# A change to a kernel

A Trainium2 kernel in raw Bass. Each change is traced through the code before it is run; then its result is given, and at the end why.

## The inputs

The reference program's inputs, by name, type and shape:

~~~text
L0_attn_inputs_embeds: float32 [8, 256, 128]
L0_attn_Wqkv: float32 [12, 384, 128]
L0_attn_bqkv: float32 [12, 384]
L0_attn_Wproj: float32 [12, 128, 128]
L0_attn_bproj: float32 [12, 128]
L0_ffn_q_w: float32 [128, 128]
L0_ffn_k_w: float32 [128, 128]
L0_ffn_v_w: float32 [128, 128]
L0_ffn_out_w: float32 [128, 128]
L0_ffn_gate_w: float32 [128, 128]
L0_ffn_gate_b: float32 [128]
L0_ffn_scale_w: float32 [16, 8]
L0_ffn_n1_g: float32 [128]
L0_ffn_n1_b: float32 [128]
L0_ffn_n2_g: float32 [128]
L0_ffn_n2_b: float32 [128]
L0_ffn_moe_gate_w: float32 [128, 8]
L0_ffn_moe_gate_b: float32 [8]
L0_ffn_w1: float32 [8, 128, 256]
L0_ffn_b1: float32 [8, 256]
L0_ffn_ln_g: float32 [8, 256]
L0_ffn_ln_b: float32 [8, 256]
L0_ffn_w2: float32 [8, 256, 128]
L0_ffn_b2: float32 [8, 128]
L0_ffn_res_scale: float32 [8]
~~~

## The kernel

This version passes the check below. Parts that the changes do not touch are left out, as marked.

~~~python
import numpy as np
import concourse.bass as bass
from concourse import mybir
from concourse.alu_op_type import AluOpType as ALU
from contextlib import ExitStack
fp32 = mybir.dt.float32
bf16 = mybir.dt.bfloat16
u32 = mybir.dt.uint32
ACT = mybir.ActivationFunctionType
AX = mybir.AxisListType
P = 128
B, T, C = 8, 256, 128
TT = T // P
NT = B * TT
L = 12
H = 16
HD = C // H
E, F = 8, 256
FC = F // P
GB = 4
Q4 = 4
# ... lines 22 to 27 stand in the diff
WCOLS = CQB
BQ = C + B
def build(nc, x_d, lw_d, lb_d, fw, consts, out_d):
    ctx = ExitStack()
    with ctx:
        def sb(name, shape, dt=fp32):
            return ctx.enter_context(nc.sbuf_tensor(name, shape, dt))
        def sem(name):
            return ctx.enter_context(nc.semaphore(name))
        X = sb("X", [P, B, TT, C])
# ... lines 38 to 44 left out
        IDN = sb("IDN", [P, P])
# ... lines 46 to 72 left out
        VT = sb("VT", [P, NT + TT, H, HD])
        VS = sb("VS", [P, NSLOT, TT, H, QW])
        PT = sb("PT", [P, 4, 2, T])
        STK = sb("STK", [P, 2, NSLOT, H, T], bf16)
        QS, KS = STK[:, 0], STK[:, 1]
        TH = sb("TH", [P, NT, P])
        X2 = sb("X2", [P, NT, C])
# ... lines 80 to 82 left out
        RC = sb("RC", [P, 2, H])
# ... lines 84 to 88 left out
        ROWS = sb("ROWS", [P, 4, C])
        MG = sb("MG", [P, E])
        ER = sb("ER", [P, 3, E])
        NH = sb("NH", [P, NT])
        ST = sb("ST", [P, NT, 6])
        MV = sb("MV", [P, NT, 2])
        VE = sb("VE", [P, NT])
# ... lines 96 to 105 stand in the diff
        B1F = TH[0:3].rearrange("p n c -> p (n c)")
        B2F = X2[0:3, 0:E].rearrange("p n c -> p (n c)")
        B1P = sb("B1P", [P, E * F], bf16)
# ... lines 109 to 128 stand in the diff
        def batches(ap):
            return ap.rearrange("p (b c) -> p b c", b=GB)
        s_const = sem("const_loaded")
        s_x = sem("x_loaded")
        s_w = [sem(f"layer_weights_loaded_{u}") for u in range(2)]
        s_zero = sem("pool_constants_set")
# ... lines 135 to 170 left out
        s_mv = sem("mean_variance_ready")
        s_ve = sem("variance_plus_eps_ready")
        s_rs = sem("rstd_ready")
# ... lines 174 to 189 left out
        s_stk = [sem(f"stack_loaded_{u}") for u in range(NSLOT)]
# ... lines 191 to 201 left out
        s_vs = sem("batch_values_ready")
# ... lines 203 to 218 left out
        s_xn = sem("x2_normalised")
        s_xg = sem("x2_scaled")
        s_x2 = sem("x2_ready")
        s_x2t = sem("x2_transposed")
        s_x2c = sem("x2t_copied")
        s_lg = sem("logits_done")
# ... lines 225 to 247 stand in the diff
        XN = X[:].rearrange("p b t c -> p (b t) c")
        cols = lambda i: slice(4 * P * i, 4 * P * (i + 1))
        flat = lambda ap: ap.rearrange("p a c -> p (a c)")
        XTF = XT[:].rearrange("p b t -> p (b t)")
        SROW = 3 * QW
        KEXP, KMAX = SROW + 3, 2 * QW + HD
        @block.sync
        def _(sp):
            sp.dma_start(AVG[:], consts["avg"]).then_inc(s_const, 16)
            for i in range(4):
                sp.dma_start(X[:, 2 * i:2 * i + 2], x_d[2 * i:2 * i + 2].rearrange("b (p t) c -> p b t c", t=TT)).then_inc(s_x, 16)
            sp.dma_start(IDN[:], consts["ident"]).then_inc(s_const, 16)
            sp.dma_start(MASK[:], consts["mask"]).then_inc(s_const, 16)
            sp.dma_start(DIAG[:], consts["diag"]).then_inc(s_const, 16)
            sp.dma_start(B1F, fw["b1"].broadcast_to([3, E * F])).then_inc(s_eb, 16)
            sp.dma_start(ALF[:], consts["alf"]).then_inc(s_eb, 16)
            sp.dma_start(B2F, fw["b2"].broadcast_to([3, E * C])).then_inc(s_ebp, 16)
# ... lines 265 to 270 stand in the diff
                    sp.dma_start(WL[:, u, 0:WCOLS], lw_d[bass.ds(2 * i + u + 2, 1)].rearrange("l p c -> p (l c)")).then_inc(s_w[u], 16)
                    sp.dma_start(BR[:, u, :], lb_d[bass.ds(2 * i + u + 2, 1), :].broadcast_to([B, 2 * C])).then_inc(s_w[u], 16)
            for n, w in QW_.items():
                sp.dma_start(w[:], fw[n]).then_inc(s_wf, 16)
            sp.dma_start(SWC[:], fw["swc"]).then_inc(s_wf, 16)
            sp.dma_start(EM[:], consts["em"]).then_inc(s_wf, 16)
            sp.dma_start(GBH[:, 0:1], fw["gb"]).then_inc(s_we, 16)
            sp.dma_start(ROWS[:], fw["rows"].broadcast_to([P, 4 * C]).rearrange("p (r c) -> p r c", r=4)).then_inc(s_we, 16)
            sp.dma_start(ER[:], fw["er"].broadcast_to([P, 3 * E]).rearrange("p (r c) -> p r c", r=3)).then_inc(s_we, 16)
            sp.dma_start(MG[:], fw["mg"]).then_inc(s_we, 16)
            sp.dma_start(W1[:], fw["w1"]).then_inc(s_we, 16)
            sp.dma_start(W2[:], fw["w2"]).then_inc(s_we, 16)
            sp.dma_start(LNW[:], fw["lnw"]).then_inc(s_we, 16)
# ... lines 284 to 292 left out
            def load_stack(n, slot):
# ... lines 294 to 296 left out
                row = 0
                for part, times in ((0, 3), (1, 2), (2, 1)):
                    for _ in range(times):
                        sp.dma_start(QS[HD * row:HD * (row + 1), slot], q[part]).then_inc(s_stk[slot], 16)
                        row += 1
                row = 0
                for parts in (3, 2, 1):
                    sp.dma_start(KS[HD * row:HD * (row + parts), slot], k[0:HD * parts]).then_inc(s_stk[slot], 16)
# ... lines 305 to 317 left out
            def sp_step(i, c, last):
                b = NSLOT * i + c
                if not last and c > 0:
                    sp.wait_ge(s_qk, 16 * b)
                    load_stack(b + 2, (c + 2) % NSLOT)
                if not last:
                    for half in range(2):
                        load_shift(b + 1, (c + 1) % NSLOT, half)
            sp_step(0, 0, False)
# ... lines 327 to 332 stand in the diff
                             ACC[:, 4 * i:4 * i + 4].rearrange("p (b t) c -> p b t c", t=TT)).then_inc(s_out, 16)
            sp.wait_ge(s_out, 64)
# ... lines 335 to 340 stand in the diff
            nc.gpsimd.tensor_copy(RT[:], IDN[:].unsqueeze(1).broadcast_to([P, B, C])).then_inc(s_zero, 1)
            nc.gpsimd.tensor_copy(IA[:, 1], IDN[:].unsqueeze(1).broadcast_to([P, B, C])).then_inc(s_zero, 1)
            with pool.Fori(0, L) as l:
                pool.wait_ge(s_kv, l + 1)
                nc.gpsimd.tensor_tensor(V8[0:B], KV[0:B, C:].unsqueeze(1).broadcast_to([B, B, C]),
# ... lines 346 to 357 stand in the diff
                t = slice(4 * i, 4 * i + 4)
                pool.wait_ge(s_mv, i + 1)
                nc.gpsimd.tensor_scalar(VE[:, t], MV[:, t, 1], EPS, None, ALU.add).then_inc(s_ve, 1)
                pool.wait_ge(s_ve, i + 1)
                nc.gpsimd.tensor_tensor(RS[:, t], VE[:, t], NH[:, t], ALU.pow).then_inc(s_rs, 1)
            for i in range(4):
                rstd(i)
            for i in range(4):
                k, c = flat(KF)[:, cols(i)], cols(i)
                pool.wait_ge(s_k1, i + 1)
                nc.gpsimd.tensor_tensor(k, k, KP[:, 0, c], ALU.subtract).then_inc(s_k1r, 1)
            for i in range(4):
                k, c = flat(KF)[:, cols(i)], cols(i)
                pool.wait_ge(s_k2, i + 1)
                nc.gpsimd.tensor_tensor(KP[:, 2, c], k, KP[:, 1, c], ALU.subtract).then_inc(s_k3, 1)
            def batch_values(b, slot):
                nc.gpsimd.tensor_copy(VS[:, slot, :, :, 0:HD], VT[:, bass.ds(b * TT, TT)]).then_inc(s_vs, 1)
            def shift_parts(n, half, first=False):
# ... lines 376 to 379 left out
                else:
                    pool.wait_ge(s_vs, NSLOT)
                nc.gpsimd.tensor_copy(SH[:, half, 1], SHF[:, half]).then_inc(s_shc, 1)
                pool.wait_ge(s_shc, m + 1)
                nc.gpsimd.tensor_tensor(SH[:, half, 2], SHF[:, half], SH[:, half, 1], ALU.subtract).then_inc(s_shd, 1)
# ... lines 385 to 389 left out
            def pool_step(i, c):
                b = NSLOT * i + c
                if c > 0:
                    pool.wait_ge(s_pv, 8 * b)
                    alone(pool, s_shd, 2 * b + 2)
                    batch_values(b + 2, (c + 2) % NSLOT)
                    pool.wait_ge(s_vs, b + 3)
# ... lines 397 to 399 left out
            with pool.Fori(0, 2) as i:
                for u in range(3):
                    pool_step(i, 1 + u)
            for i in range(4):
                pool.wait_ge(s_shd, 16)
                t = slice(4 * i, 4 * i + 4)
                pool.wait_ge(s_mv, i + 5)
# ... lines 407 to 437 stand in the diff
            pe.wait_ge(s_const, 64)
            pe.wait_ge(s_x, 64)
            for g in range(2):
                for t in range(TT):
                    last = mm(batches(bank(g, 0)), AVG[:], X[:, GB * g:GB * (g + 1), t, :], start=t == 0, stop=t == TT - 1)
                last.then_inc(s_mrow, 1)
            for b in range(B):
                for t in range(TT):
                    last = mm(bank(0, 1)[:, b:b + 1], X[:, b, t, :], AVG[:, 0:1], start=t == 0, stop=t == TT - 1)
# ... lines 447 to 459 left out
            pe.wait_ge(s_zero, 5)
            with pe.Fori(0, L // 2) as i:
                for u in range(2):
# ... lines 463 to 471 left out
                    mm(bank(0, 3)[0:B, 0:2 * C], MEAN[:], W[:, CKT:CKT + 2 * C], start=True, stop=True).then_inc(s_row, 1)
                    mm(bank(1, 3)[:, 0:B], W[:, CQT:CQT + C], MEAN[:], start=True, stop=True).then_inc(s_qbd, 1)
                    pe.wait_ge(s_v8, l + 1)
                    for g in range(2):
                        pe.wait_ge(s_pc, 2 * l + g + 1)
                        for q in range(Q4):
                            quad = slice(QW * q, QW * (q + 1))
# ... lines 479 to 641 left out
            for i in range(4):
                pe.wait_ge(s_otc, i + 1)
                mm(PS[:, 4 + i, :], QW_["gw"][:], flat(OT)[:, cols(i)], start=True, stop=True).then_inc(s_gt, 1)
            for i in range(4):
                pe.wait_ge(s_og, i + 1)
                for k in range(4):
                    last = mm(PS[:, i, k * P:(k + 1) * P], OT[:, 4 * i + k, :], QW_["ow"][:], start=True, stop=True)
                last.then_inc(s_at, 1)
            for i in range(4):
                pe.wait_ge(s_x2, i + 1)
                for k in range(4):
                    last = nc.tensor.transpose(PS[:, 4 + i, k * P:(k + 1) * P], X2[:, 4 * i + k, :], IDN[:])
                last.then_inc(s_x2t, 1)
            pe.wait_ge(s_we, 16 * 7)
            for i in range(4):
                pe.wait_ge(s_x2c, i + 1)
                for k in range(4):
# ... lines 659 to 699 stand in the diff
            for i, (g, k) in enumerate(((0, 3), (1, 3), (0, 0), (1, 0))):
                act.wait_ge(s_xct, i + 1)
                copy(XT[:, 2 * i:2 * i + 2, :], bank(g, k).rearrange("p (b t) -> p b t", b=2)).then_inc(s_xt, 1)
            act.wait_ge(s_zero, 5)
            nc.scalar.copy(MSUM[:, 0:1], IDN[:, 0:1]).then_inc(s_rt, 1)
            nc.scalar.copy(MSUM[:, 1:2], IDN[:, 0:1]).then_inc(s_rt, 1)
            with act.Fori(0, L) as l:
                for g in range(2):
                    act.wait_ge(s_p, 2 * l + g + 1)
                    copy(GV[:, GB * g:GB * (g + 1), :], batches(bank(g, 0))).then_inc(s_pc, 1)
                for g in range(2):
                    act.wait_ge(s_r, 2 * l + g + 1)
                    copy(RT[:, GB * g:GB * (g + 1), :], batches(bank(g, 3))).then_inc(s_rt, 1)
# ... lines 713 to 716 left out
                for g in range(2):
                    act.wait_ge(s_u, 2 * l + g + 1)
                    copy(U[:, GB * g:GB * (g + 1), :], batches(bank(g, 3))).then_inc(s_uc, 1)
# ... lines 720 to 727 left out
            for i in range(4):
                act.wait_ge(s_x1t, i + 1)
                copy(XTF[:, cols(i)], PS[:, i, :]).then_inc(s_xtc, 1)
            for i in range(4):
                act.wait_ge(s_kd, i + 1)
                nc.scalar.activation(flat(KF)[:, cols(i)], PS[:, i, :], ACT.Copy, scale=SCALE).then_inc(s_kf, 1)
            for i in range(4):
                act.wait_ge(s_kf, i + 1)
                copy(KP[:, 0, cols(i)], flat(KF)[:, cols(i)]).then_inc(s_k1, 1)
                act.wait_ge(s_z, i + 1)
                nc.scalar.activation(flat(TH[:])[:, cols(i)], PS[:, 4 + i, :], ACT.Tanh, scale=0.5).then_inc(s_th, 1)
            for i in range(4):
                act.wait_ge(s_qs, i + 1)
                copy(QP[:, 0, cols(i)], flat(QF)[:, cols(i)]).then_inc(s_q1, 1)
                act.wait_ge(s_k1r, i + 1)
                copy(KP[:, 1, cols(i)], flat(KF)[:, cols(i)]).then_inc(s_k2, 1)
            for i in range(4):
                act.wait_ge(s_q1r, i + 1)
                copy(QP[:, 1, cols(i)], flat(QF)[:, cols(i)]).then_inc(s_q2, 1)
            def copy_out(b, g, slot):
                act.wait_ge(s_pv, 8 * b + 2 * g + 2)
                copy(OTS[:, slot, g, :], PS[:, 6, 0:T]).then_inc(s_ot, 1)
# ... lines 750 to 767 left out
            copy_out(7, 3, 7 % NSLOT)
            for i in range(4):
                act.wait_ge(s_ott, i + 1)
                copy(flat(OT)[:, cols(i)], PS[:, i, :]).then_inc(s_otc, 1)
            act.wait_ge(s_gbh, 1)
            for i in range(4):
                act.wait_ge(s_gt, i + 1)
                nc.scalar.activation(flat(TH[:])[:, cols(i)], PS[:, 4 + i, :], ACT.Tanh, scale=0.5, bias=GBH[:, 1:2]).then_inc(s_tg, 1)
            for i in range(4):
                act.wait_ge(s_x2t, i + 1)
# ... lines 778 to 800 stand in the diff
            nc.vector.memset(ONE3[:], 0.0).then_inc(s_eb, 1)
            nc.vector.memset(B1P[:].bitcast(u32), 0).then_inc(s_eb, 1)
            dve.wait_ge(s_eb, 34)
            nc.vector.memset(ONE3[0:3, :], 1.0).then_inc(s_eb, 1)
            dve.wait_ge(s_ebp, 17)
            for full, parts, done, k in ((B1F, B1P, s_eb, 35), (B2F, B2P, s_ebp, 17)):
                nc.vector.tensor_copy(parts[0:3], full).then_inc(done, 1)
                dve.wait_ge(done, k + 1)
                nc.vector.scalar_tensor_tensor(full, parts[0:3], ALF[:, 0:1], full, ALU.mult, ALU.add).then_inc(done, 1)
# ... lines 810 to 812 left out
                nc.vector.scalar_tensor_tensor(full, parts[0:3], ALF[:, 1:2], full, ALU.mult, ALU.add).then_inc(done, 1)
                dve.wait_ge(done, k + 4)
                nc.vector.tensor_copy(parts[0:3], full).then_inc(done, 1)
            for g in range(2):
                dve.wait_ge(s_mrow, g + 1)
                for t in range(TT):
# ... lines 819 to 821 left out
                    tt(xg, xg, batches(bank(g, 0)), ALU.subtract).then_inc(s_xc, 1)
            nc.vector.tensor_copy(MEAN[:], bank(0, 1)[:, 0:B]).then_inc(s_mean, 1)
            nc.vector.tensor_copy(MEAN0[:], bank(0, 1)[:, 0:B]).then_inc(s_zero, 1)
# ... lines 825 to 827 left out
            dve.wait_ge(s_zero, 5)
            with dve.Fori(0, L // 2) as i:
                for u in range(2):
                    l = 2 * i + u
                    dve.wait_ge(s_row, l + 1)
                    tt(KV[0:B, :], bank(0, 3)[0:B, 0:2 * C], BR[:, u, :], ALU.add).then_inc(s_kv, 1)
                    dve.wait_ge(s_qbd, l + 1)
                    nc.vector.tensor_scalar(WL[:, u, CQB:CQB + B], bank(1, 3)[:, 0:B], WL[:, u, CBQ:CBQ + 1], None, ALU.add).then_inc(s_qb, 1)
# ... lines 836 to 842 left out
                    for g in range(2):
                        dve.wait_ge(s_a, 2 * l + g + 1)
                        tt(IA[:, u, GB * g:GB * (g + 1), :], batches(bank(g, 2)),
                           IDN[:].unsqueeze(1).broadcast_to([P, GB, C]), ALU.add).then_inc(s_ia, 1)
# ... lines 847 to 854 left out
            for g in range(2):
                dve.wait_ge(s_r, 2 * L + g + 1)
                tt(IR[:, GB * g:GB * (g + 1), :], batches(bank(g, 3)),
                   IDN[:].unsqueeze(1).broadcast_to([P, GB, C]), ALU.add).then_inc(s_ir, 1)
            dve.wait_ge(s_mean, L + 1)
            tt(MSUM[:], MEAN[:], MEAN0[:], ALU.add).then_inc(s_ms, 1)
# ... lines 861 to 869 left out
            def statistics(src, i, k0):
                for k in range(4):
                    o = nc.vector.bn_stats(ST[:, 4 * i + k, :], src(k))
                o.then_inc(s_st, 1)
                dve.wait_ge(s_st, k0 + i + 1)
                for k in range(4):
                    o = nc.vector.bn_aggr(MV[:, 4 * i + k, :], ST[:, 4 * i + k, :])
                o.then_inc(s_mv, 1)
# ... lines 878 to 896 left out
            for i in range(4):
                q = flat(QF)[:, cols(i)]
                dve.wait_ge(s_q1, i + 1)
                tt(q, q, QP[:, 0, cols(i)], ALU.subtract).then_inc(s_q1r, 1)
            for i in range(4):
                dve.wait_ge(s_q2, i + 1)
                tt(QP[:, 2, cols(i)], flat(QF)[:, cols(i)], QP[:, 1, cols(i)], ALU.subtract).then_inc(s_q3, 1)
# ... lines 904 to 909 left out
            def shift_part(n, half, first=False):
# ... lines 911 to 916 left out
                tt(SHF[:, half], PS[0:H, 7, 0:P], SH[:, half, 0], ALU.subtract).then_inc(s_shb, 1)
            def normalise(b, qt):
                dve.wait_ge(s_tr, 2 * b + qt + 1)
                o = PS[:, 7, :].rearrange("p (h d) -> p h d", d=QW)
                nc.vector.reciprocal(RC[:, qt, :], o[:, :, HD]).then_inc(s_rc, 1)
                dve.wait_ge(s_rc, 2 * b + qt + 1)
                tt(ON[:, bass.ds(2 * b + qt, 1), :].rearrange("p o (h d) -> p (o h) d", d=HD), o[:, :, 0:HD],
                   RC[:, qt, :].unsqueeze(2).broadcast_to([P, H, HD]), ALU.mult).then_inc(s_on, 1)
# ... lines 925 to 952 left out
            nc.vector.tensor_scalar(GBH[:, 1:2], GBH[:, 0:1], 0.5, None, ALU.mult).then_inc(s_gbh, 1)
            for i in range(4):
                dve.wait_ge(s_tg, i + 1)
                o = flat(OT)[:, cols(i)]
                nc.vector.scalar_tensor_tensor(o, flat(TH[:])[:, cols(i)], 1.0, o, ALU.add, ALU.mult).then_inc(s_og, 1)
            quad = lambda ap, i: ap[:, 4 * i:4 * i + 4, :]
            row = lambda r: ROWS[:, r, :].unsqueeze(1).broadcast_to([P, 4, C])
            for i in range(4):
                dve.wait_ge(s_at, i + 1)
                nc.vector.scalar_tensor_tensor(quad(X2, i), PS[:, i, :].rearrange("p (k c) -> p k c", k=4), 0.5, quad(XN, i),
# ... lines 963 to 978 stand in the diff
                ins.then_inc(s_rch, 1)
                dve.wait_ge(s_rch, chain[0])
            per = lambda a: a[:].unsqueeze(2).broadcast_to([P, NT, E])
            each = lambda r: ER[:, r, :].unsqueeze(1).broadcast_to([P, NT, E])
            lg, t8, l2 = (a[:] for a in RT8)
            top1, key1, top2, key2, diff, expd = R1
            red = lambda out, in_, op=ALU.max: nc.vector.tensor_reduce(out[:], in_, AX.X, op)
            dve.wait_ge(s_lg, 1)
            link(tt(lg, PS[:, 0, 0:NT * E].rearrange("p (n e) -> p n e", n=NT), each(0), ALU.add))
            link(red(top1, lg))
            link(tt(t8, lg, per(top1), ALU.is_equal))
            link(tt(t8, t8, each(2), ALU.mult))
            link(red(key1, t8))
            link(tt(t8, each(2), per(key1), ALU.is_equal))
            link(nc.vector.scalar_tensor_tensor(l2, t8, -3.0e38, lg, ALU.mult, ALU.add))
            link(red(top2, l2))
            link(tt(t8, l2, per(top2), ALU.is_equal))
            link(tt(t8, t8, each(2), ALU.mult))
# ... lines 997 to 1064 stand in the diff
        q = i // QW
        a = (i % QW) // HD * HD
        mask[i, q, a:a + HD] = SCALE
# ... lines 1068 to 1073 stand in the diff
    Wq, Wk, Wv = Wqkv[:, :C], Wqkv[:, C:2 * C], Wqkv[:, 2 * C:]
    lw = np.ascontiguousarray(np.concatenate([bqkv[:, :C, None], bproj[:, :, None], t(Wk), t(Wv), t(Wq), t(Wproj), Wq], axis=2))
    return lw, np.ascontiguousarray(bqkv[:, C:])
def kernel(**inputs):
    import concourse.bacc as bacc
    from concourse.bass_utils import run_bass_kernel_spmd
    a = {k.replace("L0_", ""): np.asarray(v) for k, v in inputs.items()}
    lw, lb = layer_pack(a["attn_Wqkv"], a["attn_bqkv"], a["attn_Wproj"], a["attn_bproj"])
    order = list(range(1, E)) + [0]
    col = lambda v: np.ascontiguousarray(v.reshape(-1, 1))
    by_unit = lambda v: v[order].reshape(E, FC, P).transpose(2, 1, 0)
    index = np.arange(E, 0, -1).astype(np.float32)
# ... lines 1086 to 1103 left out
~~~

## The check

Each version is built for the chip and then run in the instruction-level simulator with its race detector on. The run must end, and the outputs must be finite and agree with the reference within bounds. A version can fail by a data race, a semaphore race, a deadlock, NaN or inf, wrong values, a read of memory that it has not written, or a refusal by the build. The simulator fills memory that was never written with NaN and refuses most reads of bytes that still belong to an earlier tile.

## Change 1, to the kernel above

~~~diff
--- before.py
+++ after.py
@@ -22,6 +22,8 @@
 QW = P // Q4
 EPS = 1e-5
 SCALE = float(np.float32(1.0) / np.sqrt(np.float32(HD)))
+NS = (NT * P + (E - 1) * (P - 1)) // P
+NX = NS + 2
 NSLOT = 3
 CBQ, CBP, CKT, CVT, CQT, CPT, CQN = 0, 1, 2, 2 + C, 2 + 2 * C, 2 + 3 * C, 2 + 4 * C
 CQB = CQN + C
@@ -96,10 +98,17 @@
         RS = sb("RS", [P, NT])
         OT = QF
         late = STK[:].rearrange("p a b c d -> p (a b c d)").bitcast(fp32)
-        HN = late[:, 0:2048].rearrange("p (u k f) -> p u k f", u=2, k=4)
-        GT = late[:, 2048:4096].rearrange("p (u c t) -> p u c t", u=2, c=FC)
-        ACC = late[:, 4096:6144].rearrange("p (n c) -> p n c", n=NT)
-        X2T = late[:, 6144:8192]
+        la = [0]
+        def late_piece(n):
+            la[0] += n
+            return late[:, la[0] - n:la[0]]
+        X2T = late_piece(NT * P)
+        ACC = late_piece(NT * C).rearrange("p (n c) -> p n c", n=NT)
+        XS = late_piece(4 * C).rearrange("p (u k c) -> p u k c", u=2, k=2)
+        YS = late_piece(4 * C).rearrange("p (u k c) -> p u k c", u=2, k=2)
+        XST = late_piece(4 * P).rearrange("p (u t) -> p u t", u=2)
+        HN = late_piece(4 * F).rearrange("p (u k f) -> p u k f", u=2, k=2)
+        GT = late_piece(4 * F).rearrange("p (u c t) -> p u c t", u=2, c=FC)
         W1 = sb("W1", [P, E, F])
         W2 = sb("W2", [P, E, FC, C])
         LNW = sb("LNW", [P, 2, FC, E])
@@ -109,20 +118,39 @@
         B2P = sb("B2P", [P, E * C], bf16)
         ONE3 = sb("ONE3", [P, P], bf16)
         ALF = sb("ALF", [3, 2])
-        ST2 = sb("ST2", [P, 2, 4, 6])
-        MV2 = sb("MV2", [P, 2, 4, 2])
-        VE2 = sb("VE2", [P, 2, 4])
-        NG2 = sb("NG2", [P, 2, 4])
-        RS2 = sb("RS2", [P, 2, 4])
-        NB2 = sb("NB2", [P, 2, 4])
-        MK = sb("MK", [P, NT])
-        RT8 = [sb(f"RT8_{n}", [P, NT, E]) for n in range(3)]
-        OH = sb("OH", [P, NT, E])
+        ST2 = sb("ST2", [P, 2, 2, 6])
+        MV2 = sb("MV2", [P, 2, 2, 2])
+        VE2 = sb("VE2", [P, 2, 2])
+        RS2 = sb("RS2", [P, 2, 2])
+        NB = sb("NB", [P, NT])
+        vals = VT[:].rearrange("p n h d -> p (n h d)")
+        va = [0]
+        def value_piece(n, a, b):
+            va[0] += n
+            return vals[:, va[0] - n:va[0]].rearrange("p (a b) -> p a b", a=a)
+        RT8 = [value_piece(NT * E, NT, E) for n in range(3)]
+        OH = value_piece((NT + 1) * E, NT + 1, E)
+        BASE = value_piece(NT * E, NT, E)
+        UNIT = value_piece(P * 2, 2, P)
+        SC_ = value_piece(E * NT + E * E + NX, 1, E * NT + E * E + NX)[:, 0]
+        FULL = value_piece(E * NT, E, NT)
+        BEFORE = value_piece(E * E, E, E)
+        LATER = value_piece(NX * (E - 2), NX, E - 2)
+        TILES = SC_[:, 0:E * NT].rearrange("p (e k) -> p e k", e=E)
+        LOWER = SC_[:, E * NT:E * NT + E * E].rearrange("p (e d) -> p e d", e=E)
+        TILE = SC_[:, E * NT + E * E:]
+        NTILE, START = sb("NTILE", [P, E]), sb("START", [P, E])
+        SLOT, TEXP = sb("SLOT", [P, NT]), sb("TEXP", [P, NX])
+        SLOTI = sb("SLOTI", [P, NT], u32)
+        TEXPI = sb("TEXPI", [P, NX], u32)
         R1 = [sb(f"R1_{n}", [P, NT]) for n in range(6)]
         RSC = sb("RSC", [P, NT])
         WS = sb("WS", [P, NT])
+        SW = sb("SW", [P, NT])
         PS = ctx.enter_context(nc.psum_tensor("PS", [P, 8, 512], fp32))
         scr = nc.dram_tensor("parts", (2, H, 3, HD, (NT + TT) * P), bf16).ap()
+        xs_d = nc.dram_tensor("sorted_x2", (NS * P, C), fp32).ap()
+        ys_d = nc.dram_tensor("sorted_outputs", (NS * P, C), fp32).ap()
         scm = nc.dram_tensor("shifts", (NSLOT, 3, H, T), bf16).ap()
         def bank(g, k):
             return PS[:, 4 * g + k, :]
@@ -225,23 +253,40 @@
         s_rch = sem("routing_steps")
         s_ed = sem("second_weight_exponential")
         s_oh = sem("routing_ready")
-        s_acc = sem("expert_output_cleared")
+        s_zf = sem("sorted_rows_cleared")
+        s_vsz = sem("values_cleared")
+        s_sc = sem("slot_constants_loaded")
+        s_rk = sem("ranks_done")
+        s_slot = sem("slots_ready")
+        s_te = sem("tile_experts_ready")
+        s_sct = sem("x2_scattered")
+        s_xs = [sem(f"sorted_x2_loaded_{u}") for u in range(2)]
+        s_xst = sem("sorted_x2_transposed")
+        s_xsc = sem("sorted_x2t_copied")
         s_h1 = sem("hidden_done")
         s_st2 = sem("hidden_statistics_taken")
         s_mv2 = sem("hidden_mean_variance")
         s_ve2 = sem("hidden_variance_plus_eps")
-        s_rs2a = sem("hidden_rstd")
-        s_rs2 = sem("hidden_rstd_and_shift")
+        s_rs2 = sem("hidden_rstd")
         s_nrm = sem("hidden_normalised")
         s_td = sem("hidden_transposed")
         s_gl = sem("gelu_ready")
         s_y = sem("expert_output_done")
-        s_sel = sem("expert_output_selected")
-        s_mk = sem("expert_mask_ready")
+        s_yc = sem("expert_output_copied")
+        s_ys = [sem(f"sorted_outputs_stored_{u}") for u in range(2)]
+        s_got = [sem(f"outputs_gathered_{u}") for u in range(4)]
+        s_nb = sem("shift_ready")
+        s_wx = sem("weighted_x2_ready")
         s_xb = sem("x1_plus_bias_ready")
-        s_f1, s_f2, s_f3, s_f4, s_f5 = (sem(f"final_{n}") for n in ("scaled", "weighted", "normalised", "gained", "summed"))
+        s_f1, s_f2, s_f3 = (sem(f"final_{n}") for n in ("weighted", "centred", "summed"))
         s_fo = sem("output_rows_ready")
         block = ctx.enter_context(nc.Block())
+        NPAIR = NS // 2
+        assert NS % 2 == 0 and NPAIR % 2 == 1
+        def tile_experts(engine, first, n):
+            return nc.values_load_multi_w_load_instructions(
+                TEXPI[0:1, bass.ds(first, n)], engines=(engine,), min_val=0, max_val=E - 2,
+                skip_runtime_bounds_check_because="it counts E - 2 comparisons")[1]
         def alone(engine, semaphore, value):
             engine.wait_ge(semaphore, value)
             engine.nop(nofuse=True)
@@ -265,6 +310,8 @@
             for u in range(2):
                 sp.dma_start(WL[:, u, 0:WCOLS], lw_d[u]).then_inc(s_w[u], 16)
                 sp.dma_start(BR[:, u, :], lb_d[u:u + 1, :].broadcast_to([B, 2 * C])).then_inc(s_w[u], 16)
+            sp.wait_ge(s_vsz, 1)
+            sp.dma_start(xs_d.rearrange("(p n) c -> p (n c)", p=P), VS[:].rearrange("p a b c d -> p (a b c d)")[:, 0:NS * C]).then_inc(s_zf, 16)
             with sp.Fori(0, L // 2 - 1) as i:
                 for u in range(2):
                     sp.wait_ge(s_mean, 2 * i + u + 2)
@@ -327,6 +374,27 @@
             with sp.Fori(0, 2) as i:
                 for u in range(3):
                     sp_step(i, 1 + u, False)
+            sp.wait_ge(s_vs, NSLOT + 6)
+            sp.dma_start(UNIT, consts["unit"].rearrange("p (a b) -> p a b", a=2)).then_inc(s_sc, 16)
+            sp.dma_start(SC_, consts["slots"].broadcast_to([P, E * NT + E * E + NX])).then_inc(s_sc, 16)
+            sp.wait_ge(s_sct, 16 * NT)
+            def load_sorted(m, u):
+                if not isinstance(m, int) or m > 1:
+                    sp.wait_ge(s_xst, m + 1 - 2)
+                sp.dma_start(XS[:, u], xs_d[bass.ds(2 * m * P, 2 * P)].rearrange("(k p) c -> p k c", k=2)).then_inc(s_xs[u], 16)
+            def store_outputs(m, u):
+                sp.wait_ge(s_yc, m + 1)
+                sp.dma_start(ys_d[bass.ds(2 * m * P, 2 * P)].rearrange("(k p) c -> p k c", k=2), YS[:, u]).then_inc(s_ys[u], 16)
+            for m in range(4):
+                load_sorted(m, m % 2)
+            with sp.Fori(0, NPAIR // 2 - 2) as i:
+                for u in range(2):
+                    load_sorted(2 * i + u + 4, u)
+                    store_outputs(2 * i + u, u)
+            for m in range(NPAIR - 5, NPAIR):
+                if m + 4 < NPAIR:
+                    load_sorted(m + 4, m % 2)
+                store_outputs(m, m % 2)
             for i in range(4):
                 sp.wait_ge(s_fo, i + 1)
                 sp.dma_start(out_d[2 * i:2 * i + 2].rearrange("b (p t) c -> p b t c", t=TT),
@@ -335,6 +403,7 @@
         @block.gpsimd
         def _(pool):
             nc.gpsimd.memset(B2P[:], 0.0).then_inc(s_ebp, 1)
+            nc.gpsimd.memset(VS[:], 0.0).then_inc(s_vsz, 1)
             nc.gpsimd.memset(KV[:], 0.0).then_inc(s_zero, 1)
             nc.gpsimd.memset(V8[:], 0.0).then_inc(s_zero, 1)
             pool.wait_ge(s_const, 64)
@@ -346,12 +415,11 @@
                                         DIAG[:].unsqueeze(2).broadcast_to([B, B, C]), ALU.mult).then_inc(s_v8, 1)
             nc.gpsimd.memset(NH[:], -0.5).then_inc(s_stk0, 1)
             nc.gpsimd.memset(VT[:, NT:], 0.0).then_inc(s_stk0, 1)
-            nc.gpsimd.memset(VS[:], 0.0).then_inc(s_zero, 1)
+            pool.wait_ge(s_zf, 16)
+            nc.gpsimd.memset(VS[:, :, :, :, HD:HD + 1], 1.0).then_inc(s_zero, 1)
             pool.wait_ge(s_zero, 6)
-            nc.gpsimd.memset(VS[:, :, :, :, HD:HD + 1], 1.0).then_inc(s_zero, 1)
+            nc.gpsimd.memset(STK[:].bitcast(u32), 0).then_inc(s_zero, 1)
             pool.wait_ge(s_zero, 7)
-            nc.gpsimd.memset(STK[:].bitcast(u32), 0).then_inc(s_zero, 1)
-            pool.wait_ge(s_zero, 8)
             nc.gpsimd.memset(KS[SROW:SROW + 3], 1.0).then_inc(s_stk0, 1)
             pool.wait_ge(s_stk0, 3)
             def rstd(i):
@@ -407,31 +475,45 @@
                 nc.gpsimd.tensor_scalar(VE[:, t], MV[:, t, 1], EPS, None, ALU.add).then_inc(s_ve, 1)
                 pool.wait_ge(s_ve, i + 5)
                 nc.gpsimd.tensor_tensor(RS[:, t], VE[:, t], NH[:, t], ALU.pow).then_inc(s_rs, 1)
-            nc.gpsimd.memset(ACC, 0.0).then_inc(s_acc, 1)
             nc.gpsimd.tensor_tensor(XN, XN, ROWS[:, 3, :].unsqueeze(1).broadcast_to([P, NT, C]), ALU.add).then_inc(s_xb, 1)
-            def hidden_rstd(n, u):
-                alone(pool, s_mv2, n + 1)
-                nc.gpsimd.tensor_scalar(NG2[:, u], MV2[:, u, :, 0], -1.0, None, ALU.mult).then_inc(s_ve2, 1)
+            pool.wait_ge(s_slot, 1)
+            for n in range(NT):
+                nc.gpsimd.indirect_dma_start(xs_d, bass.IndirectOffsetOnAxis(SLOTI[:, n:n + 1], 0), X2[:, n, :], None).then_inc(s_sct, 16)
+            def hidden_rstd(m, u):
+                alone(pool, s_mv2, m + 1)
                 nc.gpsimd.tensor_scalar(VE2[:, u], MV2[:, u, :, 1], EPS, None, ALU.add).then_inc(s_ve2, 1)
-                alone(pool, s_ve2, 2 * n + 2)
-                nc.gpsimd.tensor_tensor(RS2[:, u], VE2[:, u], NH[:, 0:4], ALU.pow).then_inc(s_rs2a, 1)
-                pool.wait_ge(s_rs2a, n + 1)
-                nc.gpsimd.tensor_tensor(NB2[:, u], NG2[:, u], RS2[:, u], ALU.mult).then_inc(s_rs2, 1)
-            hidden_rstd(0, 0)
-            pool.wait_ge(s_oh, 1)
-            with pool.Fori(0, E - 1) as x:
-                for q in range(4):
-                    hidden_rstd(4 * x + q + 1, (q + 1) % 2)
-                    if q == 0:
-                        alone(pool, s_sel, 4 * x + 2)
-                        nc.gpsimd.tensor_copy(MK[:], OH[:, :, bass.ds(x + 1, 1)].rearrange("p n o -> p (n o)")).then_inc(s_mk, 1)
-            for r in (2, 3):
-                for i in range(4):
-                    t = slice(4 * i, 4 * i + 4)
-                    pool.wait_ge(s_mv, 4 * r + i + 1)
-                    nc.gpsimd.tensor_scalar(VE[:, t], MV[:, t, 1], EPS, None, ALU.add).then_inc(s_ve, 1)
-                    pool.wait_ge(s_ve, 4 * r + i + 1)
-                    nc.gpsimd.tensor_tensor(RS[:, t], VE[:, t], NH[:, t], ALU.pow).then_inc(s_rs, 1)
+                alone(pool, s_ve2, m + 1)
+                nc.gpsimd.tensor_tensor(RS2[:, u], VE2[:, u], NH[:, 0:2], ALU.pow).then_inc(s_rs2, 1)
+            with pool.Fori(0, NPAIR // 2) as i:
+                for u in range(2):
+                    hidden_rstd(2 * i + u, u)
+            hidden_rstd(NPAIR - 1, 0)
+            def gather(i):
+                for n in range(4 * i, 4 * i + 4):
+                    nc.gpsimd.indirect_dma_start(ACC[:, n, :], None, ys_d, bass.IndirectOffsetOnAxis(SLOTI[:, n:n + 1], 0)).then_inc(s_got[i], 16)
+            def late_rstd(r, i):
+                t = slice(4 * i, 4 * i + 4)
+                pool.wait_ge(s_mv, 4 * r + i + 1)
+                nc.gpsimd.tensor_scalar(VE[:, t], MV[:, t, 1], EPS, None, ALU.add).then_inc(s_ve, 1)
+                pool.wait_ge(s_ve, 4 * r + i + 1)
+                nc.gpsimd.tensor_tensor(RS[:, t], VE[:, t], NH[:, t], ALU.pow).then_inc(s_rs, 1)
+            for u in range(2):
+                pool.wait_ge(s_ys[u], 16 * ((NPAIR + 1 - u) // 2))
+            gather(0)
+            gather(1)
+            late_rstd(2, 0)
+            gather(2)
+            late_rstd(2, 1)
+            gather(3)
+            late_rstd(2, 2)
+            late_rstd(2, 3)
+            for i in range(4):
+                late_rstd(3, i)
+                t = slice(4 * i, 4 * i + 4)
+                pool.wait_ge(s_rs, 13 + i)
+                nc.gpsimd.tensor_tensor(VE[:, t], MV[:, t, 0], RS[:, t], ALU.mult).then_inc(s_nb, 1)
+                pool.wait_ge(s_nb, 2 * i + 1)
+                nc.gpsimd.tensor_scalar(NB[:, t], VE[:, t], -1.0, None, ALU.mult).then_inc(s_nb, 1)
         @block.tensor
         def _(pe):
             mm = nc.tensor.matmul
@@ -659,41 +741,69 @@
                     n = 4 * i + k
                     last = mm(PS[:, 0, n * E:(n + 1) * E], X2T[:, n * P:(n + 1) * P], MG[:], start=True, stop=True)
             last.then_inc(s_lg, 1)
-            def hidden(x, q):
-                for k in range(4):
-                    out = PS[:, 2 * (q % 2) + k // 2, :].rearrange("p (k f) -> p k f", k=2)
-                    if k % 2 == 0:
-                        mm(out, ONE3[:], B1P[:, bass.ds(x * F, F)].unsqueeze(1).broadcast_to([P, 2, F]), start=True, stop=False)
-                    n = 4 * q + k
-                    last = mm(out[:, k % 2, :], X2T[:, n * P:(n + 1) * P], W1[:, bass.ds(x, 1), :].rearrange("p o f -> p (o f)"),
-                              start=False, stop=k % 2 == 1)
+            pe.wait_ge(s_sc, 32)
+            pe.wait_ge(s_oh, 1)
+            rank = PS[:, 1, 0:(NT + 1) * E].rearrange("p (n e) -> p n e", e=E)
+            mm(rank, UNIT[:, 0], OH, start=True, stop=False)
+            for n in range(NT):
+                last = mm(rank[:, n + 1:], UNIT[:, 1], OH[:, n:n + 1].broadcast_to([P, NT - n, E]), start=False, stop=n == NT - 1)
+            last.then_inc(s_rk, 1)
+            def turn_x(h, u):
+                pe.wait_ge(s_xs[u], 16 * h + 16)
+                for k in range(2):
+                    last = nc.tensor.transpose(PS[:, 4 + u, k * P:(k + 1) * P], XS[:, u, k], IDN[:])
+                last.then_inc(s_xst, 1)
+            def hidden(m, u, x):
+                pe.wait_ge(s_xsc, m + 1)
+                for k in range(2):
+                    out = PS[:, u, k * F:(k + 1) * F]
+                    mm(out, ONE3[:], B1P[:, bass.ds(x[k] * F, F)], start=True, stop=False)
+                    last = mm(out, XST[:, u, k * P:(k + 1) * P], W1[:, bass.ds(x[k], 1), :].rearrange("p o f -> p (o f)"),
+                              start=False, stop=True)
                 last.then_inc(s_h1, 1)
+            def turn_hidden(m, u):
+                pe.wait_ge(s_nrm, m + 1)
+                for c in range(FC):
+                    for k in range(2):
+                        last = nc.tensor.transpose(PS[:, 2 + u, (2 * c + k) * P:(2 * c + k + 1) * P], HN[:, u, k, c * P:(c + 1) * P], IDN[:])
+                last.then_inc(s_td, 1)
+            def output(m, u, x):
+                pe.wait_ge(s_gl, m + 1)
+                if not isinstance(m, int) or m > 1:
+                    pe.wait_ge(s_yc, m + 1)
+                for k in range(2):
+                    out = PS[:, 6 + u, k * C:(k + 1) * C]
+                    mm(out, ONE3[:], B2P[:, bass.ds(x[k] * C, C)], start=True, stop=False)
+                    for c in range(FC):
+                        last = mm(out, GT[:, u, c, k * P:(k + 1) * P], W2[:, bass.ds(x[k], 1), c, :].rearrange("p o c -> p (o c)"),
+                                  start=False, stop=c == FC - 1)
+                last.then_inc(s_y, 1)
             pe.wait_ge(s_eb, 40)
             pe.wait_ge(s_ebp, 22)
-            pe.wait_ge(s_oh, 1)
-            hidden(0, 0)
-            with pe.Fori(0, E - 1) as x:
-                for q in range(4):
-                    n = 4 * x + q
-                    pe.wait_ge(s_nrm, n + 1)
-                    hidden(x + (q + 1) // 4, (q + 1) % 4)
-                    pe.wait_ge(s_nrm, n + 2)
-                    pe.wait_ge(s_gl, 2 * n + 1)
-                    for c in range(FC):
-                        for k in range(4):
-                            last = nc.tensor.transpose(PS[:, 4 + c, k * P:(k + 1) * P], HN[:, q % 2, k, c * P:(c + 1) * P], IDN[:])
-                        last.then_inc(s_td, 1)
-                    for p in ([q - 1] if q in (1, 2) else [2, 3] if q == 3 else []):
-                        n = 4 * x + p
-                        pe.wait_ge(s_gl, 2 * n + 3)
-                        pe.wait_ge(s_sel, n + 1)
-                        out = PS[:, 6 + p % 2, :].rearrange("p (k c) -> p k c", k=4)
-                        mm(out, ONE3[:], B2P[:, bass.ds(x * C, C)].unsqueeze(1).broadcast_to([P, 4, C]), start=True, stop=False)
-                        for k in range(4):
-                            for c in range(FC):
-                                last = mm(out[:, k, :], GT[:, p % 2, c, k * P:(k + 1) * P],
-                                          W2[:, bass.ds(x, 1), c, :].rearrange("p o c -> p (o c)"), start=False, stop=k == 3 and c == FC - 1)
-                        last.then_inc(s_y, 1)
+            pe.wait_ge(s_te, 1)
+            x = tile_experts(mybir.EngineType.PE, 0, 4)
+            turn_x(0, 0)
+            turn_x(0, 1)
+            hidden(0, 0, x[0:2])
+            turn_x(1, 0)
+            hidden(1, 1, x[2:4])
+            turn_hidden(0, 0)
+            with pe.Fori(0, NPAIR // 2 - 1) as i:
+                x = tile_experts(mybir.EngineType.PE, 4 * i, 8)
+                for u in range(2):
+                    m = 2 * i + u
+                    turn_x(i + 1 + u, 1 - u)
+                    hidden(m + 2, u, x[4 + 2 * u:6 + 2 * u])
+                    turn_hidden(m + 1, 1 - u)
+                    output(m, u, x[2 * u:2 * u + 2])
+            m = NPAIR - 3
+            x = tile_experts(mybir.EngineType.PE, 2 * m, 6)
+            hidden(m + 2, 0, x[4:6])
+            turn_hidden(m + 1, 1)
+            output(m, 0, x[0:2])
+            turn_hidden(m + 2, 0)
+            output(m + 1, 1, x[2:4])
+            output(m + 2, 0, x[4:6])
         @block.scalar
         def _(act):
             copy = lambda out, in_: nc.scalar.activation(out, in_, ACT.Copy)
@@ -778,23 +888,32 @@
                 copy(X2T[:, cols(i)], PS[:, 4 + i, :]).then_inc(s_x2c, 1)
             act.wait_ge(s_rch, 12)
             nc.scalar.activation(R1[5][:], R1[4][:], ACT.Exp).then_inc(s_ed, 1)
-            nc.scalar.copy(RC[:, 0, 0:1], IDN[:, 0:1]).then_inc(s_nrm, 1)
-            nc.scalar.copy(RC[:, 0, 1:2], IDN[:, 0:1]).then_inc(s_gl, 1)
-            def normalise_hidden(n, u):
-                act.wait_ge(s_rs2, n + 1)
-                for k in range(4):
-                    o = nc.scalar.activation(HN[:, u, k, :], PS[:, 2 * u + k // 2, (k % 2) * F:(k % 2 + 1) * F], ACT.Identity,
-                                             scale=RS2[:, u, k:k + 1], bias=NB2[:, u, k:k + 1])
-                o.then_inc(s_nrm, 1)
-            normalise_hidden(0, 0)
-            with act.Fori(0, E - 1) as x:
-                for q in range(4):
-                    n = 4 * x + q
-                    normalise_hidden(n + 1, (q + 1) % 2)
+            def gelu(m, u, x):
+                alone(act, s_td, m + 1)
+                for k in range(2):
                     for c in range(FC):
-                        alone(act, s_td, 2 * n + c + 1)
-                        nc.scalar.activation(GT[:, q % 2, c, :], PS[:, 4 + c, :], ACT.Gelu,
-                                             scale=LNW[:, 0, c, bass.ds(x, 1)], bias=LNW[:, 1, c, bass.ds(x, 1)]).then_inc(s_gl, 1)
+                        o = nc.scalar.activation(GT[:, u, c, k * P:(k + 1) * P], PS[:, 2 + u, (2 * c + k) * P:(2 * c + k + 1) * P], ACT.Gelu,
+                                                 scale=LNW[:, 0, c, bass.ds(x[k], 1)], bias=LNW[:, 1, c, bass.ds(x[k], 1)])
+                o.then_inc(s_gl, 1)
+            def copy_output(h, u, m):
+                if not isinstance(h, int) or h > 0:
+                    act.wait_ge(s_ys[u], 16 * h)
+                act.wait_ge(s_y, m + 1)
+                copy(YS[:, u].rearrange("p k c -> p (k c)"), PS[:, 6 + u, 0:2 * C]).then_inc(s_yc, 1)
+            act.wait_ge(s_te, 1)
+            gelu(0, 0, tile_experts(mybir.EngineType.Activation, 0, 2))
+            with act.Fori(0, NPAIR // 2) as i:
+                x = tile_experts(mybir.EngineType.Activation, 4 * i, 8)
+                for u in range(2):
+                    m = 2 * i + 1 + u
+                    gelu(m, 1 - u, x[2 + 2 * u:4 + 2 * u])
+                    copy_output(i, u, m - 1)
+            copy_output(NPAIR // 2, 0, NPAIR - 1)
+            for i in range(4):
+                act.wait_ge(s_nb, 2 * i + 2)
+                for n in range(4 * i, 4 * i + 4):
+                    o = nc.scalar.activation(ACC[:, n, :], ACC[:, n, :], ACT.Identity, scale=RS[:, n:n + 1], bias=NB[:, n:n + 1])
+                o.then_inc(s_fo, 1)
         @block.vector
         def _(dve):
             tt = nc.vector.tensor_tensor
@@ -963,16 +1082,18 @@
                                                ALU.mult, ALU.add).then_inc(s_xp, 1)
                 dve.wait_ge(s_xp, i + 1)
                 statistics(lambda k: X2[:, 4 * i + k, :], i, 4)
-            for i in range(4):
-                dve.wait_ge(s_rs, 4 + i + 1)
-                for k in range(4):
-                    n = 4 * i + k
-                    o = nc.vector.tensor_scalar(X2[:, n, :], X2[:, n, :], MV[:, n, 0:1], RS[:, n:n + 1], ALU.subtract, ALU.mult)
+            stt = nc.vector.scalar_tensor_tensor
+            for i in range(4):
+                dve.wait_ge(s_mv, 4 + i + 1)
+                for n in range(4 * i, 4 * i + 4):
+                    o = stt(X2[:, n, :], X2[:, n, :], MV[:, n, 0:1], ROWS[:, 0, :], ALU.subtract, ALU.mult)
                 o.then_inc(s_xn, 1)
                 dve.wait_ge(s_xn, i + 1)
-                tt(quad(X2, i), quad(X2, i), row(0), ALU.mult).then_inc(s_xg, 1)
-                dve.wait_ge(s_xg, i + 1)
-                tt(quad(X2, i), quad(X2, i), row(1), ALU.add).then_inc(s_x2, 1)
+                dve.wait_ge(s_rs, 4 + i + 1)
+                for n in range(4 * i, 4 * i + 4):
+                    o = stt(X2[:, n, :], X2[:, n, :], RS[:, n:n + 1], ROWS[:, 1, :], ALU.mult, ALU.add)
+                o.then_inc(s_x2, 1)
+            dve.wait_ge(s_vs, NSLOT + 6)
             chain = [0]
             def link(ins):
                 chain[0] += 1
@@ -997,68 +1118,88 @@
             link(red(key2, t8))
             link(tt(diff[:], top2[:], top1[:], ALU.subtract))
             link(tt(key1[:], key1[:], key2[:], ALU.min))
-            link(tt(OH[:], each(2), per(key1), ALU.is_equal))
-            link(tt(t8, OH[:], each(1), ALU.mult))
+            link(tt(OH[:, 0:NT], each(2), per(key1), ALU.is_equal))
+            nc.vector.memset(OH[:, NT:], 0.0).then_inc(s_oh, 1)
+            link(tt(t8, OH[:, 0:NT], each(1), ALU.mult))
             link(red(RSC, t8, ALU.add))
             dve.wait_ge(s_ed, 1)
             link(nc.vector.tensor_scalar(key1[:], expd[:], 1.0, None, ALU.add))
             link(nc.vector.reciprocal(key2[:], key1[:]))
             link(tt(top1[:], expd[:], key2[:], ALU.mult))
-            tt(WS[:], top1[:], key2[:], ALU.add).then_inc(s_oh, 1)
-            dve.wait_ge(s_acc, 1)
-            nc.vector.tensor_copy(RC[:, 1, 1:2], IDN[:, 0:1]).then_inc(s_sel, 1)
-            nc.vector.tensor_copy(RC[:, 1, 2:3], IDN[:, 0:1]).then_inc(s_sel, 1)
-            def hidden_statistics(n, u):
-                dve.wait_ge(s_h1, n + 1)
-                for k in range(4):
-                    o = nc.vector.bn_stats(ST2[:, u, k, :], PS[:, 2 * u + k // 2, (k % 2) * F:(k % 2 + 1) * F])
+            link(tt(WS[:], top1[:], key2[:], ALU.add))
+            rank = PS[:, 1, 0:(NT + 1) * E].rearrange("p (n e) -> p n e", e=E)
+            dve.wait_ge(s_rk, 1)
+            link(tt(FULL, rank[:, NT, :].unsqueeze(2).broadcast_to([P, E, NT]), TILES, ALU.is_gt))
+            link(red(NTILE, FULL, ALU.add))
+            link(tt(BEFORE, LOWER, NTILE[:].unsqueeze(1).broadcast_to([P, E, E]), ALU.mult))
+            link(red(START, BEFORE, ALU.add))
+            link(stt(BASE, START[:].unsqueeze(1).broadcast_to([P, NT, E]), float(P), rank[:, 0:NT, :], ALU.mult, ALU.add))
+            link(tt(BASE, BASE, OH[:, 0:NT], ALU.mult))
+            link(red(SLOT, BASE, ALU.add))
+            nc.vector.tensor_copy(SLOTI[:], SLOT[:]).then_inc(s_slot, 1)
+            link(tt(LATER, TILE.unsqueeze(2).broadcast_to([P, NX, E - 2]), START[:, 2:E].unsqueeze(1).broadcast_to([P, NX, E - 2]), ALU.is_ge))
+            link(red(TEXP, LATER, ALU.add))
+            nc.vector.tensor_copy(TEXPI[:], TEXP[:]).then_inc(s_te, 1)
+            link(tt(SW[:], RSC[:], WS[:], ALU.mult))
+            link(nc.vector.tensor_scalar(diff[:], WS[:], 1.0, None, ALU.add))
+            for n in range(NT):
+                o = nc.vector.tensor_scalar(TH[:, n, :], X2[:, n, :], diff[:, n:n + 1], None, ALU.mult)
+            o.then_inc(s_wx, 1)
+            def copy_x(m, u):
+                dve.wait_ge(s_xst, m + 1)
+                if not isinstance(m, int) or m > 1:
+                    dve.wait_ge(s_h1, m + 1 - 2)
+                nc.vector.tensor_copy(XST[:, u], PS[:, 4 + u, 0:2 * P]).then_inc(s_xsc, 1)
+            def hidden_statistics(m, u):
+                dve.wait_ge(s_h1, m + 1)
+                for k in range(2):
+                    o = nc.vector.bn_stats(ST2[:, u, k, :], PS[:, u, k * F:(k + 1) * F])
                 o.then_inc(s_st2, 1)
-                alone(dve, s_st2, n + 1)
-                for k in range(4):
+                alone(dve, s_st2, m + 1)
+                for k in range(2):
                     o = nc.vector.bn_aggr(MV2[:, u, k, :], ST2[:, u, k, :])
                 o.then_inc(s_mv2, 1)
+            def hidden_normalise(m, u):
+                dve.wait_ge(s_rs2, m + 1)
+                for k in range(2):
+                    o = nc.vector.tensor_scalar(HN[:, u, k, :], PS[:, u, k * F:(k + 1) * F], MV2[:, u, k, 0:1], RS2[:, u, k:k + 1],
+                                                ALU.subtract, ALU.mult)
+                o.then_inc(s_nrm, 1)
+            copy_x(0, 0)
+            copy_x(1, 1)
             hidden_statistics(0, 0)
-            with dve.Fori(0, E - 1) as x:
-                for q in range(4):
-                    hidden_statistics(4 * x + q + 1, (q + 1) % 2)
-                    for p in ([q - 1] if q in (1, 2) else [2, 3] if q == 3 else []):
-                        dve.wait_ge(s_y, 4 * x + p + 1)
-                        alone(dve, s_mk, x + 1)
-                        nc.vector.copy_predicated(quad(ACC, p), MK[:, 4 * p:4 * p + 4].bitcast(u32).unsqueeze(2).broadcast_to([P, 4, C]),
-                                                  PS[:, 6 + p % 2, :].rearrange("p (k c) -> p k c", k=4)).then_inc(s_sel, 1)
-            dve.wait_ge(s_sel, 4 * (E - 1) + 2)
+            copy_x(2, 0)
+            with dve.Fori(0, NPAIR // 2 - 1) as i:
+                for u in range(2):
+                    m = 2 * i + u
+                    hidden_statistics(m + 1, 1 - u)
+                    hidden_normalise(m, u)
+                    copy_x(m + 3, 1 - u)
+            m = NPAIR - 3
+            hidden_statistics(m + 1, 1)
+            hidden_normalise(m, 0)
+            hidden_statistics(m + 2, 0)
+            hidden_normalise(m + 1, 1)
+            hidden_normalise(m + 2, 0)
             dve.wait_ge(s_xb, 1)
-            stt = nc.vector.scalar_tensor_tensor
-            for i in range(4):
-                for k in range(4):
-                    n = 4 * i + k
-                    o = stt(ACC[:, n, :], ACC[:, n, :], RSC[:, n:n + 1], X2[:, n, :], ALU.mult, ALU.add)
+            for i in range(4):
+                dve.wait_ge(s_got[i], 64)
+                for n in range(4 * i, 4 * i + 4):
+                    o = stt(ACC[:, n, :], ACC[:, n, :], SW[:, n:n + 1], TH[:, n, :], ALU.mult, ALU.add)
                 o.then_inc(s_f1, 1)
                 dve.wait_ge(s_f1, i + 1)
-                for k in range(4):
-                    n = 4 * i + k
-                    o = stt(ACC[:, n, :], ACC[:, n, :], WS[:, n:n + 1], X2[:, n, :], ALU.mult, ALU.add)
+                statistics(lambda k: ACC[:, 4 * i + k, :], i, 8)
+                dve.wait_ge(s_mv, 8 + i + 1)
+                for n in range(4 * i, 4 * i + 4):
+                    o = stt(ACC[:, n, :], ACC[:, n, :], MV[:, n, 0:1], ROWS[:, 2, :], ALU.subtract, ALU.mult)
                 o.then_inc(s_f2, 1)
-                dve.wait_ge(s_f2, i + 1)
-                statistics(lambda k: ACC[:, 4 * i + k, :], i, 8)
             for i in range(4):
                 dve.wait_ge(s_rs, 8 + i + 1)
-                for k in range(4):
-                    n = 4 * i + k
-                    o = nc.vector.tensor_scalar(ACC[:, n, :], ACC[:, n, :], MV[:, n, 0:1], RS[:, n:n + 1], ALU.subtract, ALU.mult)
+                for n in range(4 * i, 4 * i + 4):
+                    o = stt(ACC[:, n, :], ACC[:, n, :], RS[:, n:n + 1], XN[:, n, :], ALU.mult, ALU.add)
                 o.then_inc(s_f3, 1)
                 dve.wait_ge(s_f3, i + 1)
-                tt(quad(ACC, i), quad(ACC, i), row(2), ALU.mult).then_inc(s_f4, 1)
-                dve.wait_ge(s_f4, i + 1)
-                tt(quad(ACC, i), quad(ACC, i), quad(XN, i), ALU.add).then_inc(s_f5, 1)
-                dve.wait_ge(s_f5, i + 1)
                 statistics(lambda k: ACC[:, 4 * i + k, :], i, 12)
-            for i in range(4):
-                dve.wait_ge(s_rs, 12 + i + 1)
-                for k in range(4):
-                    n = 4 * i + k
-                    o = nc.vector.tensor_scalar(ACC[:, n, :], ACC[:, n, :], MV[:, n, 0:1], RS[:, n:n + 1], ALU.subtract, ALU.mult)
-                o.then_inc(s_fo, 1)
 def host_consts():
     mask = np.zeros((P, Q4, QW), np.float32)
     for i in range(P):
@@ -1068,6 +1209,8 @@
     return {"avg": np.full((P, P), 1.0 / T, np.float32), "ident": np.eye(P, dtype=np.float32), "mask": mask,
             "diag": (np.eye(B) * T).astype(np.float32),
             "alf": np.array([[0, 0], [-1, 0], [-1, -1]], np.float32),
+            "unit": np.concatenate([np.triu(np.ones((P, P)), 1), np.ones((P, P))], axis=1).astype(np.float32),
+            "slots": np.concatenate([np.tile(P * np.arange(NT), E), np.tril(np.ones((E, E)), -1).reshape(-1), np.arange(NX)])[None].astype(np.float32),
             "em": np.kron(np.eye(H), np.ones((HD, HD))).astype(np.float32)}
 def layer_pack(Wqkv, bqkv, Wproj, bproj):
     t = lambda a: np.swapaxes(a, 1, 2)
~~~

### Trace

1. The diff, in order.
   - NS and NX are added.
   - The late views over STK are re-cut: X2T, ACC, XS, YS, XST, HN, GT.
   - ST2, MV2, VE2, RS2 shrink. NB, SW and the slot and tile-expert tensors are added, and the router scratch moves into VT.
   - DRAM xs_d and ys_d are added.
   - Semaphores are replaced, with s_yc, s_ys, s_xs, s_xst, s_xsc, s_got, s_te and s_slot among the new ones.
   - SP zeroes xs_d from VS, loads UNIT and SC_, then loads XS and stores YS per pair of tiles.
   - GpSimd gets the early VS clear, renumbered s_zero waits, 16 scatters, per-pair rstd and 16 gathers.
   - PE gets the rank matmuls (bank 1) and a pipeline: hidden in banks 0-1, HN transposes 2-3, XS transposes 4-5, outputs 6-7.
   - ACT gets gelu, copy_output and the final normalisation. DVE gets slots, copy_x, statistics and normalise.
   - The host gains "unit" and "slots".

2. Sizes. NS = (2048 + 889)//128 = 22, NX = 24, NPAIR = 11, so both assertions hold. STK holds 2*3*16*256 = 24576 bf16, or 12288 fp32. The late pieces end at 2048, 4096, 4608, 5120, 5632, 6656 and 7680, which fits. VT has 18*128 = 2304 floats. Its pieces end at 384, 520, 648, 904, 1120, 1248, 1312 and 1456, which fits.

3. Is VT free when reused? `batch_values` raises s_vs. Six steps follow the first NSLOT, so the last value is 9. DVE and SP both wait `s_vs, NSLOT + 6` = 9 before writing there. PE waits s_sc 32 before UNIT is read, and DVE reads SC_ only after s_rk, which follows that wait. Closed for the printed readers.

4. Does the zeroing of xs_d race? The VS memset raises s_vsz. SP waits for 1, then stores VS[:, 0:2816] of 3072 floats. GpSimd waits `s_zf, 16` before it rewrites VS, and its scatters come later still. The s_zero total falls from 8 to 7: five early, ones to 6, STK to 7. The printed waits of 6 and 7 match. Any wait on s_zero in left-out lines is not visible.

5. Ranks. OH[:, 0:NT] is finished by `link` before the memset of OH[:, NT:] raises s_oh to 1. UNIT[:, 0] sums lower partitions, and UNIT[:, 1] adds each column n to rank[:, n+1:], of width NT - n. Only the first matmul has start=True, and the bank is shared by this one group. NTILE is the ceiling of count/128. START is the exclusive sum. TEXP counts starts of experts 2 to 7, giving 0 to 6. The min of two descending keys never picks column 0. The slots are distinct and below 22*128. The arithmetic holds, and PE waits s_te before bank 1 is overwritten.

6. Table reads. The ACT loop has 5 trips, the last loading at 16 for 8 entries, ending at 24 = NX. The PE loop has 4 trips, the last loading 12 to 19, and the tail loads 16 to 21. All are in bounds.

7. Input side of the pipeline. Loads 0 and 1 are free. Load 2 waits s_xst >= 1 and load 3 waits >= 2. Transposes 0 and 1 raise s_xst to 2, and copy_x(0) and copy_x(1) raise s_xsc to 2. hidden(0) waits 1 and hidden(1) waits 2. turn_x(1, 0) is pair 2 in bank 4; it follows hidden(0), whose s_xsc wait covered the read of bank 4. copy_x(2) waits s_h1 >= 1, reached by hidden(0). Closed.

8. Hidden side. DVE statistics(0) leads GpSimd to raise s_rs2 to 1. In DVE's loop, statistics(1) waits s_h1 2, then normalise(0) raises s_nrm to 1. PE's turn_hidden(0, 0) waits for exactly 1 and raises s_td to 1. ACT's gelu(0) waits 1 and raises s_gl to 1. HN reuse is covered because hidden(m) stands after turn_hidden(m-2), and the Trainium skill's tensor engine page says matmuls complete in program order.

9. Output side, first PE trip, i = 0, u = 0, m = 0. turn_x(1, 1) needs load 3, issued after s_xst 2, so it runs. hidden(2) needs s_xsc 3, which copy_x(2) gives. turn_hidden(1, 1) needs s_nrm 2. DVE's next trip gives it after copy_x(3), statistics(2) and rs2 2, so it runs. Then output(0): `pe.wait_ge(s_gl, m + 1)` is 1, which is met.

10. The next lines are `if not isinstance(m, int) or m > 1: pe.wait_ge(s_yc, m + 1)`. Inside `pe.Fori`, m = 2*i + u is a register expression, so the wait is emitted on the first trip too, with value 1. Who raises s_yc? Only `copy(YS[:, u]..., PS[:, 6 + u, 0:2 * C]).then_inc(s_yc, 1)` in copy_output. For pair 0 that stands behind `act.wait_ge(s_y, m + 1)`, which is s_y >= 1. s_y is raised only by `last.then_inc(s_y, 1)` at the end of output, which stands behind PE's wait.

11. Is there a pre-increment that would shift the count by two? The old version had dummy copies raising s_nrm, s_gl and s_sel, but those are removed. s_yc is a new name, so no unchanged left-out line can raise it. store_outputs uses `s_yc, m + 1` for "pair m copied", so the count starts at zero. The sibling waits read `m + 1 - 2`, which is what freeing a two-deep bank takes. Here the value asks for the copy of the very pair about to be produced.

12. State at the stop. PE holds at s_yc >= 1 with s_yc = 0. ACT does gelu(1), since s_td reached 2, then holds at s_y >= 1. SP's first store_outputs waits s_yc >= 1. DVE later lacks s_xst 5 for copy_x(4), and GpSimd then lacks s_mv2. Nothing outside this cycle can raise either semaphore. Trips m = 1 and the tail m = 8, 9, 10 have the same form.

13. Remaining places. The gathers wait s_ys[0] >= 96 and s_ys[1] >= 80, matching 6 and 5 stores. The s_got waits of 64 match four DMAs each. TH reuse follows DVE's own earlier reads. The 16 scatters go to one tensor with unique rows and are all awaited by s_sct 256. The new DVE operands take at most one PSUM tensor each.

14. Weighing. The PE/ACT cycle on s_yc and s_y is certain on every schedule and is met in the first loop trip, before any output row exists. No printed access before it shows a certain race or unwritten read. The forecast is that the run stops with engines waiting on each other.

Verdict before the run: it deadlocks (chance of passing: 3 in 100).

### Result

The version deadlocked.

~~~text
DeadlockException: Deadlock detected!
simulate(): machine quiescent with 6 timeline(s) still parked — deadlock:
  Core 0: PE waits for ACT, ACT waits for PE.
  The program has branches, so an instruction said to be still to come may never run.
  Core 0: PE is stuck at I-4705 (FusedRegOps, just before kernel.py:776): expert_output_copied (Sem229) is 0 and must be >= 1. ACT I-3583 (Activation, kernel.py:809) would add 1, but ACT is stuck at it; 2 more instructions would add to it.
  Core 0: ACT is stuck at I-3583 (Activation, kernel.py:809): expert_output_done (Sem228) is 0 and must be >= 1. PE I-2598 (Matmult, kernel.py:778) would add 1, but comes 11 instructions after I-4705, where PE is stuck; 4 more instructions would add to it.
  Core 0: DVE is stuck at I-4454 (EventSemaphore, just before kernel.py:1152): sorted_x2_transposed (Sem218) is 4 and must be >= 5. PE I-2516 (Matmult, kernel.py:754) adds 1 on each pass of its loop, and PE is stuck in that loop at I-4705; 1 more instruction would add to it.
  Core 0: PL is stuck at I-741 (EventSemaphore, just before kernel.py:484): hidden_mean_variance (Sem222) is 3 and must be >= 4. DVE I-4428 (BNStatsAggregate, kernel.py:1160) adds 1 on each pass of its loop, and DVE is stuck in that loop at I-4454; 3 more instructions would add to it.
  Core 0: SP is stuck at I-4661 (FusedRegOps, just before kernel.py:387): expert_output_copied (Sem229) is 0 and must be >= 1. ACT I-3583 (Activation, kernel.py:809) would add 1, but ACT is stuck at it; 2 more instructions would add to it.
~~~

## Trying a fix

Steps 10 to 12 found it: PE at I-4705 needs `expert_output_copied` (Sem229) >= 1 at 0, and ACT at I-3583 needs `expert_output_done` (Sem228) >= 1. The wait must count only earlier copies; `m` does, and unlike `m + 1 - 2` never goes negative in `pe.Fori`.

~~~diff
--- before.py
+++ after.py
@@ -771,5 +771,5 @@
                 pe.wait_ge(s_gl, m + 1)
                 if not isinstance(m, int) or m > 1:
-                    pe.wait_ge(s_yc, m + 1)
+                    pe.wait_ge(s_yc, m)
                 for k in range(2):
                     out = PS[:, 6 + u, k * C:(k + 1) * C]
~~~

The first trip waits for 0 and runs. Later `output(m)` waits for the copy of pair m - 1, which ACT makes after gelu(m) and output(m - 1), both already reachable; it also covers the copy of pair m - 2 that frees the bank. The tail waits 8, 9 and 10 are likewise met. The stricter order forbids some overlap of copy and output. The remaining risk is a fault in the scatter, gather or final phase, hidden so far by the stop. Chance of passing: 88 in 100.

The patched version passed the check.

The pass confirms that the stop is gone and that the later scatter, gather and final phases hold in the simulator; the patched version was not run on a chip. The patch cures the fault but over-orders: `output(m)` now also waits for the copy of pair m - 1, which lies in the other bank, and gives up that overlap. The `s_gl` wait already covers pair m - 2, so by the printed order deleting the guard and its wait would do.

## Why change 1 failed

The deciding rule comes from the code: a wait must not require an increment that depends on the waiter's own later instruction. Before the change, two dummy DVE copies raised `s_sel` ahead of the loop, so the wait for n + 1 asked only for the selection of group n - 2, a group being four tiles. Now ACT issues `gelu(m)` after the copy of pair m - 2, and the Trainium skill's PSUM page calls ScalarE's queue strict FIFO. A chip would hang too (not run); the skill's page on debugging hangs names unsatisfiable waits.

The trace in hindsight. The forecast of the trace was right. Step 10 decided it by pairing PE's `s_yc` wait with ACT's `s_y` wait, and step 11 excluded a pre-increment. Step 12's parked state agrees with the message. Recounted and holding: 22 sorted tiles, 11 pairs, late pieces ending at 7680 of 12288, value pieces at 1456 of 2304, and `s_ys` waits of 96 and 80. The patched version's pass settles, for the simulator, the left-out waits on `s_zero` and readers of `VT` that steps 3 and 4 left open.

To carry over. When a change adds a wait that frees a two-deep buffer in a software pipeline, put in the first pair's number and check that the increment it asks for does not depend on the instruction behind the wait. Check too whether a guard such as `isinstance(m, int)` still emits the wait on a loop's first trip, and whether another wait already covers the buffer.
